# A change to a kernel

A Trainium2 kernel in raw Bass. Each change is traced through the code before it is run; then its result is given, and at the end why.

## The inputs

The reference program's inputs, by name, type and shape:

~~~text
dense_ctx: float32 [1024, 16]
ids: int32 [1024, 39]
tbl_0: float32 [1000, 16]
tbl_1: float32 [1250, 16]
tbl_2: float32 [1250, 16]
tbl_3: float32 [125000, 16]
tbl_4: float32 [12500, 16]
tbl_5: float32 [1000, 16]
tbl_6: float32 [125000, 16]
tbl_7: float32 [1250, 16]
tbl_8: float32 [125000, 16]
tbl_9: float32 [1000, 16]
tbl_10: float32 [12500, 16]
tbl_11: float32 [12500, 16]
tbl_12: float32 [125000, 16]
tbl_13: float32 [1000, 16]
tbl_14: float32 [125000, 16]
tbl_15: float32 [1250, 16]
tbl_16: float32 [12500, 16]
tbl_17: float32 [1000, 16]
tbl_18: float32 [1250, 16]
tbl_19: float32 [1000, 16]
tbl_20: float32 [1250, 16]
tbl_21: float32 [1000, 16]
tbl_22: float32 [125000, 16]
tbl_23: float32 [125000, 16]
tbl_24: float32 [1250, 16]
tbl_25: float32 [12500, 16]
tbl_26: float32 [1250, 16]
tbl_27: float32 [1000, 16]
tbl_28: float32 [1250, 16]
tbl_29: float32 [1000, 16]
tbl_30: float32 [1000, 16]
tbl_31: float32 [125000, 16]
tbl_32: float32 [1000, 16]
tbl_33: float32 [125000, 16]
tbl_34: float32 [1250, 16]
tbl_35: float32 [125000, 16]
tbl_36: float32 [12500, 16]
tbl_37: float32 [125000, 16]
tbl_38: float32 [1000, 16]
W_top1: float32 [272, 512]
b_top1: float32 [512]
W_top2: float32 [512, 256]
b_top2: float32 [256]
W_top3: float32 [256, 1]
L0_rec_w0: float32 [39, 39, 128]
L0_rec_w1: float32 [39, 64, 128]
L0_rec_w2: float32 [39, 64, 128]
L0_rec_b0: float32 [128]
L0_rec_b1: float32 [128]
L0_rec_b2: float32 [128]
~~~

## The kernel

This version passes the check below.

~~~python
from contextlib import ExitStack
import concourse.bass as bass
from concourse import mybir
F32 = mybir.dt.float32
F32R = mybir.dt.float32r
I32 = mybir.dt.int32
ALU = mybir.AluOpType
ACT = mybir.ActivationFunctionType
AX_X = mybir.AxisListType.X
P = 128
FIELDS = 39
DIM = 16
SHIFTS = FIELDS // 2 + 1
SPC = P // FIELDS
ROWS0 = SPC * FIELDS
CHUNKS0 = -(-SHIFTS // SPC)
XROWS = FIELDS + CHUNKS0 * SPC - 1
UNITS = 128
HALF = UNITS // 2
CHUNKS = (FIELDS + 1) // 2
N = 512
DPT = N // P
TPB = DIM // DPT
PAIRS = CHUNKS // 2
PAIRS0 = -(-CHUNKS0 // 2)
KINDS = {1: "UVPPUPVPVP", 0: "UUUU", 2: "UUVUPUVPUP"}
ORDER = (1, 0, 2)
EARLY_OUT = (0, 2, 3) + (4,) * PAIRS
SPLITS = {layer: len(kinds) - kinds.count("U") for layer, kinds in KINDS.items()}
PE_ORDER = {1: (0, 1, 2, 3, 4, 5, 6, 7, 8, 9), 2: (0, 1, 2, 3, 4, 5, 6, 7, 8, 9)}
WHOLE_SLOTS = 6
SPLIT_SLOTS = 4
GATHERS_AFTER = {1: (0, 1, 0, 0, 8), 2: (2, 2, 2)}
GATHERS_OF_TILE = (10, 10, 11, 8)
D2_AFTER = 6
XT_AFTER = 3
X1_AFTER = 2
TRANSPOSES_AFTER = 1
ADD_01_AFTER = 7
DEFER = 2
LOADS = 5
CPL = CHUNKS // LOADS
TWICE = 2
TOGETHER = TPB
D0_AFTER = 5
AHEAD = 2
WARM_UP = 28
class Tile:
    def __init__(self, first, turn=None):
        self.first, self.turn = first, turn
    def plus(self, n):
        return Tile(self.first + n, self.turn)
    def count(self, each, offset=0):
        fixed = each * self.first + offset
        return fixed if self.turn is None else self.turn * (each * TPB) + fixed
    def blocks(self, each=1, offset=0):
        fixed = each * (self.first // TPB) + offset
        return fixed if self.turn is None else self.turn * each + fixed
    def visits(self, ring, each=1, offset=0):
        fixed = each * (self.first // ring) + offset
        return fixed if self.turn is None else self.turn * (each * TPB // ring) + fixed
def wait(eng, semaphore, value):
    if not isinstance(value, int) or value > 0:
        eng.wait_ge(semaphore, value)
def build_kernel(nc, dense_ctx, ids, tables, W_top1, b_top1, W_top2, b_top2, W_top3,
                 w0, w1, w2, b0, b1, b2, y):
    B = ids.shape[0]
    BLOCKS = B // P
    TILES = BLOCKS * TPB
    CTX = dense_ctx.shape[1]
    T1 = W_top1.shape[1]
    T2 = W_top2.shape[1]
    M1, M2 = T1 // P, T2 // P
    LOOP0 = AHEAD
    TURNS = (TILES - 2 * AHEAD) // TPB
    WEIGHT_LOADS = 11
    x_rows = nc.dram_tensor("x_rows", (TILES, XROWS, N), F32, kind="Internal").ap()
    w0_k = nc.dram_tensor("w0_k", (FIELDS, XROWS, UNITS), F32, kind="Internal").ap()
    w0_h = nc.dram_tensor("w0_h", (XROWS, FIELDS, UNITS), F32, kind="Internal").ap()
    with ExitStack() as ctx:
        def sb(name, shape, dt=F32):
            return ctx.enter_context(nc.sbuf_tensor(name, shape, dt))
        def bank(name):
            return ctx.enter_context(nc.psum_tensor(name, [P, N], F32))
        def sem(name):
            return ctx.enter_context(nc.semaphore(name))
        ident = sb("ident", [P, P])
        w0s = sb("w0s", [P, CHUNKS0, UNITS])
        split_chunks = [(layer, 2 * j + i) for layer in (1, 2) for j in range(PAIRS)
                        for i in range(2) if KINDS[layer][j] != "U"]
        whole_chunks = [(layer, 2 * j + i) for layer in (1, 2) for j in range(PAIRS)
                        for i in range(2) if KINDS[layer][j] == "U"]
        w_whole = sb("w_whole", [P, len(whole_chunks), UNITS])
        w_head = sb("w_head", [P, len(split_chunks), UNITS], F32R)
        w_rest = sb("w_rest", [P, len(split_chunks), UNITS], F32R)
        bias = sb("bias", [P, 3])
        bias_t1 = sb("bias_t1", [P, M1])
        bias_t2 = sb("bias_t2", [P, M2])
        wt3 = sb("wt3", [P, M2])
        ctx_rows = sb("ctx_rows", [P, BLOCKS, CTX])
        idx_all = sb("idx_all", [P, BLOCKS, FIELDS], I32)
        idx = sb("idx", [P, FIELDS], I32)
        gathered = sb("gathered", [P, FIELDS, DIM])
        emb = sb("emb", [P, SPC, FIELDS * DIM])
        xt_and_ctx = sb("xt_and_ctx", [HALF + CTX, 2, N])
        xt = xt_and_ctx[0:FIELDS]
        ctx_t = xt_and_ctx[HALF:HALF + CTX].rearrange("p a n -> p (a n)")
        x_shift = sb("x_shift", [P, CHUNKS0, N])
        ring = sb("ring", [FIELDS, XROWS])
        selector = x_shift[0:FIELDS, 1:3, :].rearrange("p c n -> p (c n)")[:, 0:CHUNKS0 * ROWS0]
        selector = selector.rearrange("p (c q) -> p c q", q=ROWS0)
        x_rep = sb("x_rep", [P, LOADS + TWICE, CPL, N])
        whole = sb("whole", [P, WHOLE_SLOTS, 2, N])
        head = sb("head", [P, SPLIT_SLOTS, 2, N], F32R)
        rest = sb("rest", [P, SPLIT_SLOTS, 2, N], F32R)
        w0a, w0b = (whole[:, slot].rearrange("p a n -> p (a n)")[:, 0:CHUNKS0 * UNITS]
                    .rearrange("p (c s) -> p c s", s=UNITS) for slot in range(2))
        direct01 = sb("direct01", [P, P, DIM])
        direct2 = sb("direct2", [P, P, DIM])
        w_loaded = {layer: place.rearrange("p c n -> p (c n)")[:, 0:CHUNKS * UNITS]
                    .rearrange("p (c s) -> p c s", s=UNITS)
                    for layer, place in ((1, x_rep[:, LOADS:].rearrange("p g c n -> p (g c) n")),
                                         (2, whole[:, 2:5].rearrange("p w a n -> p (w a) n")))}
        flat = x_rep[:].rearrange("p g c n -> p (g c n)")
        at = [0]
        def in_x_rep(rows, size, first=0):
            at[0] += size
            return flat[first:first + rows, at[0] - size:at[0]]
        wt1 = in_x_rep(P, 2 * T1).rearrange("p (c m) -> p c m", c=2)
        wt1c = in_x_rep(CTX, T1, HALF)
        wt2 = in_x_rep(P, M1 * T2).rearrange("p (c m) -> p c m", c=M1)
        assert at[0] <= TWICE * CPL * N
        h1 = [x_shift[:, 0:M1, :], in_x_rep(P, M1 * N).rearrange("p (m n) -> p m n", m=M1)]
        h2 = in_x_rep(P, M2 * B).rearrange("p (m n) -> p m n", m=M2)
        y_row = in_x_rep(1, B)
        sum01 = sb("sum01", [P, B])
        sum2 = sb("sum2", [P, B])
        z = [bank("z_even"), bank("z_odd")]
        x0_bank = [bank("x0_even"), bank("x0_odd")]
        x12_banks = ctx.enter_context(nc.psum_tensor("x12_banks", [P, 2, N], F32))
        x1_bank, x2_bank = x12_banks[:, 0, :], x12_banks[:, 1, :]
        whole_psum = ctx.enter_context(nc.psum_tensor("whole_psum", [P, 2, N], F32))
        first_shift = [whole_psum, x12_banks, whole_psum, x12_banks]
        mlp = [whole_psum[:, 0, :], whole_psum[:, 1, :], x0_bank[0][:], x0_bank[1][:]]
        s_w0_ext = sem("w0_extended")
        s_w0_load = sem("w0_loaded")
        s_w0_zero = sem("w0_zeroed")
        s_w0 = sem("w0_ready")
        s_w12_zero = sem("w12_zeroed")
        s_w = sem("weights_loaded")
        s_ident0 = sem("ident_zeroed")
        s_ident = sem("ident_ready")
        s_ring = sem("ring_ready")
        s_first = sem("first_rows_copied")
        s_select = sem("first_shift_selected")
        s_ids = sem("ids_loaded")
        s_idx = sem("idx_ready")
        s_gather = sem("gather_landed")
        s_emb = sem("emb_ready")
        s_x0 = sem("x0_transposed")
        s_xt = sem("xt_ready")
        s_stored = sem("x_rows_stored")
        s_shift = sem("x_shift_loaded")
        s_rep = [sem(f"x_rep_loaded_{g}") for g in range(LOADS + TWICE)]
        s_prod = sem("products_made")
        s_head = sem("heads_made")
        s_rest_p = sem("rests_made_by_pool")
        s_rest_v = sem("rests_made_by_vector")
        s_used = sem("products_used")
        s_split_h = sem("weight_heads_made")
        s_split = sem("weights_split")
        s_wt = sem("top_weights_loaded")
        s_x1 = sem("x1_ready")
        s_x2 = sem("x2_ready")
        s_d01 = sem("direct01_ready")
        s_d2 = sem("direct2_ready")
        s_sum01 = sem("sum01_ready")
        s_sum2 = sem("sum2_ready")
        s_ctx_t = sem("ctx_transposed")
        s_ctx = sem("ctx_ready")
        s_mm = sem("mlp_bank_full")
        s_act = sem("mlp_bank_read")
        s_out = sem("y_stored")
        def before(t, layer, j, kinds="UPV"):
            def among(which, upto=None):
                return sum(kind in kinds for kind in KINDS[which][:upto])
            here = among(layer, j)
            if t.turn is None and t.first < 0:
                return here
            last = t.turn is None and t.first == TILES - 1
            for which in ORDER[:ORDER.index(layer)]:
                if not (which == 0 and last):
                    here += among(which)
            return t.count(sum(among(which) for which in ORDER), among(0) + here)
        def number(t, layer, j, kinds):
            return before(Tile(t.first), layer, j, kinds)
        def rep_place(t, g):
            return g + LOADS if g < TWICE and t.first % 2 else g
        def wait_rep(eng, t, g):
            eng.wait_ge(s_rep[rep_place(t, g)], t.visits(2, 32, 32) if g < TWICE else t.count(32, 32))
        run_order = [(step, layer, j) for step in range(-1, TILES) for layer in ORDER
                     if (step >= 0 or layer == 0) and (step < TILES - 1 or layer != 0)
                     for j in range(len(KINDS[layer]))]
        def earlier(t, layer, j, kinds, back):
            now = run_order.index((t.first, layer, j))
            found = [x for x in run_order[:now] if KINDS[x[1]][x[2]] in kinds]
            if len(found) < back:
                return None
            step, layer, j = found[-back]
            return Tile(step, t.turn), layer, j
        def kind_of(product):
            return KINDS[product[1]][product[2]]
        def wait_used(eng, product):
            t, layer, j = product
            place = j if layer == 0 else PE_ORDER[layer].index(j)
            eng.wait_ge(s_used, before(t, layer, 0) + place + 1)
        def wait_rest(eng, product):
            kind = kind_of(product)
            eng.wait_ge(s_rest_p if kind == "P" else s_rest_v, before(*product, kind) + 1)
        def split_slot(product):
            return number(*product, "PV") % SPLIT_SLOTS
        in_period = TPB * sum(kind in "UP" for kinds in KINDS.values() for kind in kinds)
        def ring_place(product):
            return number(*product, "UP") % in_period % WHOLE_SLOTS
        place_of = {(step, layer, j): ring_place((Tile(step), layer, j)) for step, layer, j in run_order
                    if KINDS[layer][j] in "UP"}
        def before_in_place(t, layer, j):
            now = run_order.index((t.first, layer, j))
            found = [x for x in run_order[:now] if place_of.get(x) == place_of[t.first, layer, j]]
            if not found:
                return None
            step, layer, j = found[-1]
            return Tile(step, t.turn), layer, j
        def whole_slot(product):
            return whole[:, ring_place(product)]
        def stage(t, layer):
            if t.turn is None and t.first < 0:
                return 0
            last = t.turn is None and t.first == TILES - 1
            return t.count(3, {1: 1, 0: 2, 2: 3}[layer] - (1 if last and layer == 2 else 0))
        def z_of(t, layer):
            return z[stage(Tile(t.first), layer) % 2]
        REPEATED = [[0, HALF], [2 * N, CPL], [1, N]]
        def source(row, first, pattern):
            return bass.AP(tensor=row.tensor, offset=row.offset + first * N, ap=pattern)
        def steps(eng, body, turns=TURNS):
            for t in range(-AHEAD, LOOP0):
                body(Tile(t))
            with eng.Fori(0, turns) as turn:
                for k in range(TPB):
                    body(Tile(LOOP0 + k, turn))
            for t in range(LOOP0 + turns * TPB, TILES):
                body(Tile(t))
        def has_layers12(t):
            return t.turn is not None or t.first >= 0
        def has_layer0(t):
            return t.turn is not None or -1 <= t.first < TILES - 1
        def has_transposes(t):
            return t.turn is not None or t.first < TILES - AHEAD
        mlp_jobs = [(layer, half, m) for half in range(B // N)
                    for layer, chunks in ((1, M1), (2, M2), (3, 1)) for m in range(chunks)]
        early_jobs = M1
        def mlp_bank(n):
            return mlp[2 + n % 2] if n < early_jobs else mlp[n % len(mlp)]
        def is_last(t):
            return t.turn is None and t.first == TILES - 1
        block = ctx.enter_context(nc.Block())
        @block.sync
        def _(sp):
            sp.dma_start(idx_all[:], ids.rearrange("(b p) f -> p b f", p=P)).then_inc(s_ids, 16)
            sp.dma_start(w0_k[:, 0:FIELDS, :], w0).then_inc(s_w0_ext, 16)
            sp.dma_start(w0_k[:, FIELDS:, :], w0[:, 0:XROWS - FIELDS, :]).then_inc(s_w0_ext, 16)
            sp.dma_start(w0_h[0:FIELDS, :, :], w0).then_inc(s_w0_ext, 16)
            sp.dma_start(w0_h[FIELDS:, :, :], w0[0:XROWS - FIELDS, :, :]).then_inc(s_w0_ext, 16)
            sp.wait_ge(s_w0_ext, 64)
            sp.wait_ge(s_w0_zero, 2)
            kf = w0_k.rearrange("h k s -> (h k) s")
            hf = w0_h.rearrange("h k s -> (h k) s")
            for r in range(SPC):
                n = CHUNKS0 - (SPC * (CHUNKS0 - 1) + r >= SHIFTS)
                rows = slice(FIELDS * r, FIELDS * (r + 1))
                sp.dma_start(w0a[rows, 0:n, :], bass.AP(
                    tensor=kf.tensor, offset=r * UNITS,
                    ap=[[(XROWS + 1) * UNITS, FIELDS], [SPC * UNITS, n], [1, UNITS]])).then_inc(s_w0_load, 16)
                c0 = 1 if r == 0 else 0
                sp.dma_start(w0b[rows, c0:n, :], bass.AP(
                    tensor=hf.tensor, offset=(SPC * c0 + r) * FIELDS * UNITS,
                    ap=[[(FIELDS + 1) * UNITS, FIELDS], [SPC * FIELDS * UNITS, n - c0],
                        [1, UNITS]])).then_inc(s_w0_load, 16)
            whole_rows = (CHUNKS - 1) * P
            sp.wait_ge(s_w12_zero, 2)
            for layer, w in ((1, w1), (2, w2)):
                rows = w.rearrange("h k s -> (h k) s")
                sp.dma_start(w_loaded[layer][:, 0:CHUNKS - 1, :],
                             rows[0:whole_rows].rearrange("(c p) s -> p c s", p=P)).then_inc(s_w, 16)
                sp.dma_start(w_loaded[layer][0:HALF, CHUNKS - 1, :], rows[whole_rows:]).then_inc(s_w, 16)
            for n, b in enumerate((b0, b1, b2)):
                sp.dma_start(bias[:, n:n + 1], b.rearrange("(s a) -> s a", a=1)).then_inc(s_w, 16)
            sp.dma_start(bias_t1[:], b_top1.rearrange("(m p) -> p m", p=P),
                         allow_slow_non_contiguous=True).then_inc(s_w, 16)
            sp.dma_start(bias_t2[:], b_top2.rearrange("(m p) -> p m", p=P),
                         allow_slow_non_contiguous=True).then_inc(s_w, 16)
            sp.dma_start(wt3[:], W_top3.rearrange("(c p) a -> p (c a)", p=P),
                         allow_slow_non_contiguous=True).then_inc(s_w, 16)
            sp.dma_start(ctx_rows[:], dense_ctx.rearrange("(b p) c -> p b c", p=P)).then_inc(s_w, 16)
            def load_rep(t, groups):
                nxt = t.plus(1)
                row = x_rows[nxt.count(1)] if nxt.turn is None else x_rows[bass.ds(nxt.count(1), 1)]
                for g in groups:
                    user = t.plus(-1) if g < TWICE else t
                    if user.turn is not None or user.first >= 0:
                        sp.wait_ge(s_prod, before(user, 2, (g + 1) * (CPL // 2)))
                    elif t.first == 0 and g == 0:
                        sp.wait_ge(s_split, 1)
                    place = rep_place(nxt, g)
                    sp.dma_start(x_rep[0:HALF, place], source(row, 2 * CPL * g, REPEATED)).then_inc(s_rep[place], 16)
            def body(t):
                first = has_layer0(t) and not has_layers12(t)
                if has_layer0(t):
                    load_rep(t, range(LOADS if first else TWICE))
                if has_transposes(t):
                    nxt = t.plus(AHEAD)
                    row = x_rows[nxt.count(1)] if nxt.turn is None else x_rows[bass.ds(nxt.count(1), 1)]
                    wait(sp, s_xt, nxt.count(1, 1))
                    now = xt[:, nxt.first % 2, :]
                    sp.dma_start(source(row, 0, [[N, FIELDS], [1, N]]), now).then_inc(s_stored, 16)
                    if has_layer0(t):
                        sp.wait_ge(s_prod, before(t, 0, PAIRS0))
                    sp.dma_start(source(row, FIELDS, [[N, XROWS - FIELDS], [1, N]]),
                                 now[0:XROWS - FIELDS, :]).then_inc(s_stored, 16)
                    wait(sp, s_stored, nxt.count(32, 32))
                    for r in range(SPC if has_layer0(t) else 0):
                        src = source(row, r, [[N, FIELDS], [SPC * N, CHUNKS0], [1, N]])
                        sp.dma_start(x_shift[FIELDS * r:FIELDS * (r + 1), :, :], src).then_inc(s_shift, 16)
                if has_layer0(t) and not first:
                    load_rep(t, range(TWICE, LOADS))
            steps(sp, body)
            sp.wait_ge(s_prod, before(Tile(TILES - 2), 2, PAIRS))
            sp.dma_start(wt1, W_top1[0:2 * P].rearrange("(c p) m -> p c m", p=P)).then_inc(s_wt, 16)
            sp.dma_start(wt1c, W_top1[2 * P:]).then_inc(s_wt, 16)
            sp.dma_start(wt2, W_top2.rearrange("(c p) m -> p c m", p=P)).then_inc(s_wt, 16)
            sp.wait_ge(s_w0_load, 16 * 2 * SPC)
            sp.wait_ge(s_out, 16)
        @block.gpsimd
        def _(pool):
            def new_indices(b):
                src = idx_all[:, b, :] if isinstance(b, int) else idx_all[:, bass.ds(b, 1), :]
                nc.gpsimd.tensor_copy(idx[:], src).then_inc(s_idx, 1)
            def gather(f):
                nc.gpsimd.indirect_dma_start(
                    gathered[:, f, :], None, tables[f],
                    bass.IndirectOffsetOnAxis(ap=idx[:, f:f + 1], axis=0)).then_inc(s_gather, 16)
            def rests(t, layer, fields, refill=None):
                split = [j for j, kind in enumerate(KINDS[layer]) if kind == "P"]
                for n, j in enumerate(split):
                    product = t, layer, j
                    if j == split[-1] and refill is not None:
                        refill()
                        refill = None
                    pool.wait_ge(s_head, before(t, layer, j, "PV") + 1)
                    nc.gpsimd.tensor_tensor(rest[:, split_slot(product)], whole_slot(product),
                                            head[:, split_slot(product)].bitcast(F32),
                                            ALU.subtract).then_inc(s_rest_p, 1)
                    for _ in range(GATHERS_AFTER[layer][n] if refill is None else 0):
                        if fields:
                            gather(fields.pop(0))
                while layer == 2 and fields:
                    gather(fields.pop(0))
            pool.wait_ge(s_ids, 16)
            new_indices(0)
            pool.wait_ge(s_idx, 1)
            for f in range(FIELDS):
                if f == FIELDS // 2:
                    pool.wait_ge(s_ident0, 1)
                    nc.gpsimd.affine_select(out=ident[:], in_=ident[:], compare_op=ALU.not_equal, fill=1.0,
                                            base=0, pattern=[[-1, P]], channel_multiplier=1).then_inc(s_ident, 1)
                gather(f)
            pool.wait_ge(s_emb, 1)
            new_indices(1)
            pool.wait_ge(s_idx, 2)
            early = list(range(FIELDS))
            for f in early[:13]:
                gather(f)
            del early[:13]
            def body(t):
                if not has_layers12(t):
                    return
                ahead = t.plus(AHEAD)
                k = ahead.first % TPB
                refill = None
                if t.turn is None and t.first < LOOP0:
                    fields = early[:13]
                    del early[:13]
                elif t.turn is None and ahead.blocks(1, 1) >= BLOCKS:
                    fields = []
                else:
                    first = sum(GATHERS_OF_TILE[:k])
                    fields = list(range(first, first + GATHERS_OF_TILE[k]))
                    if k == 0:
                        def refill():
                            pool.wait_ge(s_emb, ahead.blocks(1, 1))
                            new_indices(ahead.blocks(1, 1))
                            pool.wait_ge(s_idx, ahead.blocks(1, 2))
                rests(t, 1, fields, refill)
                rests(t, 2, fields)
            steps(pool, body, TURNS - 1)
        @block.scalar
        def _(act):
            act.wait_ge(s_w, 16 * WEIGHT_LOADS)
            for n, (layer, c) in enumerate(split_chunks):
                mm = nc.scalar.copy(w_head[:, n, :], w_loaded[layer][:, c, :])
            mm.then_inc(s_split_h, 1)
            act.wait_ge(s_ctx_t, 1)
            for half in range(B // N):
                nc.scalar.copy(ctx_t[:, half * N:(half + 1) * N], mlp[half][0:CTX, :]).then_inc(s_ctx, 1)
            def relu(out, z_rows, b):
                return nc.scalar.activation(out, z_rows, ACT.Relu, bias=b)
            def relu_by_sample(direct, t, z_rows, b):
                d = t.first % TPB * DPT
                return relu(direct[:, :, d:d + DPT].rearrange("p b d -> p d b"),
                            z_rows.rearrange("p (d b) -> p d b", d=DPT), b)
            def mlp_out(n):
                layer, half, m = mlp_jobs[n]
                full = mlp_bank(n)
                act.wait_ge(s_mm, n + 1)
                if layer == 1:
                    relu(h1[half][:, m, :], full, bias_t1[:, m:m + 1]).then_inc(s_act, 1)
                elif layer == 2:
                    relu(h2[:, m, half * N:(half + 1) * N], full, bias_t2[:, m:m + 1]).then_inc(s_act, 1)
                else:
                    nc.scalar.copy(y_row[:, half * N:(half + 1) * N], full[0:1, :]).then_inc(s_act, 1)
            def load_odd_rows(t, groups):
                nxt = t.plus(1)
                row = x_rows[nxt.count(1)] if nxt.turn is None else x_rows[bass.ds(nxt.count(1), 1)]
                act.wait_ge(s_stored, nxt.count(32, 32))
                for g in groups:
                    user = t.plus(-1) if g < TWICE else t
                    if user.turn is not None or user.first >= 0:
                        act.wait_ge(s_prod, before(user, 2, (g + 1) * (CPL // 2)))
                    place = rep_place(nxt, g)
                    act.dma_start(x_rep[HALF:P, place],
                                  source(row, 2 * CPL * g + 1, REPEATED)).then_inc(s_rep[place], 16)
            def heads(t, layer, upto=None, start=0, loads={}):
                split = [j for j, kind in enumerate(KINDS[layer]) if kind != "U"]
                for j in split[start:upto]:
                    product = t, layer, j
                    act.wait_ge(s_prod, before(t, layer, j) + 1)
                    last = earlier(t, layer, j, "PV", SPLIT_SLOTS)
                    if last is not None:
                        wait_used(act, last)
                    src = whole_slot(product) if kind_of(product) == "P" else whole_psum[:]
                    nc.scalar.copy(head[:, split_slot(product)], src).then_inc(s_head, 1)
                    if j in loads:
                        load_odd_rows(t, loads[j])
            def out_layer2(t):
                act.wait_ge(s_used, before(t, 2, PAIRS))
                if t.first % TOGETHER == 0:
                    wait(act, s_sum2, t.visits(TOGETHER))
                relu_by_sample(direct2, t, z_of(t, 2)[:], bias[:, 2:3]).then_inc(s_d2, 1)
            def transposed(t):
                nxt = t.plus(AHEAD)
                if nxt.first % TPB == 0:
                    act.wait_ge(s_gather, nxt.blocks(16 * FIELDS, 16 * FIELDS))
                    wait(act, s_x0, nxt.count(1))
                    nc.scalar.copy(emb[:], gathered[:].rearrange("p f d -> p (f d)").unsqueeze(1)
                                   .to_broadcast([P, SPC, FIELDS * DIM])).then_inc(s_emb, 1)
                act.wait_ge(s_x0, nxt.count(1, 1))
                wait(act, s_stored, nxt.count(32, -32))
                nc.scalar.copy(xt[:, nxt.first % 2, :],
                               x0_bank[nxt.first % 2][0:FIELDS, :]).then_inc(s_xt, 1)
            def out_layer1(t):
                zz = z_of(t, 1)
                act.wait_ge(s_used, before(t, 1, PAIRS))
                relu(x2_bank[0:HALF, :], zz[0:HALF, :], bias[0:HALF, 1:2]).then_inc(s_x2, 1)
                relu(x2_bank[HALF:P, :], zz[0:HALF, :], bias[0:HALF, 1:2]).then_inc(s_x2, 1)
                if t.first % TOGETHER == 0:
                    wait(act, s_sum01, t.visits(TOGETHER))
                relu_by_sample(direct01[HALF:P], t, zz[HALF:P, :], bias[HALF:P, 1:2]).then_inc(s_d01, 1)
            def next_x1(t):
                zz = z_of(t, 0)
                act.wait_ge(s_used, before(t, 0, PAIRS0))
                relu(x1_bank[0:HALF, :], zz[0:HALF, :], bias[0:HALF, 0:1]).then_inc(s_x1, 1)
                relu(x1_bank[HALF:P, :], zz[0:HALF, :], bias[0:HALF, 0:1]).then_inc(s_x1, 1)
            def next_direct(t):
                nxt = t.plus(1)
                if nxt.first % TOGETHER == 0:
                    wait(act, s_sum01, nxt.visits(TOGETHER))
                relu_by_sample(direct01[0:HALF], nxt, z_of(t, 0)[HALF:P, :], bias[HALF:P, 0:1]).then_inc(s_d01, 1)
            def body(t):
                if not has_layers12(t):
                    if has_transposes(t):
                        transposed(t)
                    if not has_layer0(t):
                        nc.scalar.copy(x_shift[0:ROWS0, 0, :], x0_bank[0][0:ROWS0, :]).then_inc(s_first, 1)
                    else:
                        load_odd_rows(t, range(LOADS))
                        next_x1(t)
                        next_direct(t)
                    return
                for n in range(SPLITS[1] + 1):
                    if n == D2_AFTER and (t.turn is not None or t.first > 0):
                        out_layer2(t.plus(-1))
                    if n == XT_AFTER and has_transposes(t):
                        transposed(t)
                    heads(t, 1, start=n, upto=n + 1, loads={1: [0], 2: [1]} if has_layer0(t) else {})
                out_layer1(t)
                for n in range(SPLITS[2] + 1):
                    if n == X1_AFTER and has_layer0(t):
                        next_x1(t)
                    if n == D0_AFTER and has_layer0(t):
                        next_direct(t)
                    if is_last(t):
                        for job in range(EARLY_OUT[n], EARLY_OUT[n + 1]):
                            mlp_out(job)
                    heads(t, 2, start=n, upto=n + 1, loads={6: [2], 7: [3], 9: [4]} if has_layer0(t) else {})
            steps(act, body)
            out_layer2(Tile(TILES - 1))
            for n in range(early_jobs, len(mlp_jobs)):
                mlp_out(n)
            act.wait_ge(s_act, len(mlp_jobs))
            act.dma_start(y.rearrange("b a -> a b"), y_row).then_inc(s_out, 16)
            act.wait_ge(s_out, 16)
        @block.vector
        def _(dve):
            for w in (w0a, w0b):
                nc.vector.memset(w, 0.0).then_inc(s_w0_zero, 1)
            for w in w_loaded.values():
                nc.vector.memset(w[HALF:P, CHUNKS - 1, :], 0.0).then_inc(s_w12_zero, 1)
            nc.vector.memset(ident[:], 0.0).then_inc(s_ident0, 1)
            dve.wait_ge(s_w0_load, 16 * 2 * SPC)
            nc.vector.tensor_tensor(w0s[0:ROWS0], w0a[0:ROWS0], w0b[0:ROWS0], ALU.add).then_inc(s_w0, 1)
            dve.wait_ge(s_w0, 1)
            dve.wait_ge(s_w, 16 * WEIGHT_LOADS)
            for n, (layer, c) in enumerate(whole_chunks):
                nc.vector.tensor_copy(w_whole[:, n, :], w_loaded[layer][:, c, :])
            dve.wait_ge(s_split_h, 1)
            for n, (layer, c) in enumerate(split_chunks):
                last = nc.vector.tensor_tensor(w_rest[:, n, :], w_loaded[layer][:, c, :],
                                               w_head[:, n, :].bitcast(F32), ALU.subtract)
            last.then_inc(s_split, 1)
            dve.wait_ge(s_ident, 1)
            nc.vector.tensor_copy(ring[:, 0:FIELDS], ident[0:FIELDS, 0:FIELDS]).then_inc(s_ring, 1)
            nc.vector.tensor_copy(ring[:, FIELDS:XROWS], ident[0:FIELDS, 0:XROWS - FIELDS]).then_inc(s_ring, 1)
            dve.wait_ge(s_ring, 2)
            windows = bass.AP(tensor=ring[:].tensor, offset=ring[:].offset,
                              ap=[list(ring[:].ap[0]), [SPC, CHUNKS0], [1, SPC], [1, FIELDS]])
            nc.vector.tensor_copy(selector.rearrange("p c (r h) -> p c r h", r=SPC), windows).then_inc(s_ring, 1)
            def product(t, layer, j, xk, x0, rows):
                now = t, layer, j
                if kind_of(now) == "V":
                    out = whole_psum
                    last = earlier(t, layer, j, "V", 1)
                    if last is not None:
                        wait_rest(dve, last)
                else:
                    out = whole_slot(now)
                    last = before_in_place(t, layer, j)
                    if last is not None and kind_of(last) == "U":
                        wait_used(dve, last)
                    elif last is not None:
                        wait_rest(dve, last)
                width = x0.shape[1]
                nc.vector.tensor_tensor(out[0:rows, 0:width, :],
                                        xk[0:rows, :].unsqueeze(1).to_broadcast([rows, width, N]),
                                        x0, ALU.mult).then_inc(s_prod, 1)
            def rest_of(product):
                dve.wait_ge(s_head, before(*product, "PV") + 1)
                nc.vector.tensor_tensor(rest[:, split_slot(product)], whole_psum[:],
                                        head[:, split_slot(product)].bitcast(F32),
                                        ALU.subtract).then_inc(s_rest_v, 1)
            def layer12(t, layer, xk, between):
                later = []
                for j in range(PAIRS):
                    if layer == 1 and (2 * j) % CPL == 0:
                        wait_rep(dve, t, 2 * j // CPL)
                    c = 2 * j % CPL
                    product(t, layer, j, xk, x_rep[:, rep_place(t, 2 * j // CPL), c:c + 2, :], P)
                    if KINDS[layer][j] == "V":
                        later.append(j)
                    if j in between:
                        between[j]()
                    while later and (later[0] <= j - DEFER or j == PAIRS - 1 or
                                     KINDS[layer][j + 1] == "V"):
                        rest_of((t, layer, later.pop(0)))
            def add_dims(out, direct, t, done):
                b = t.blocks()
                cols = out[:, b * P:(b + 1) * P] if t.turn is None else out[:, bass.ds(b * P, P)]
                nc.vector.tensor_reduce(cols, direct[:], AX_X, ALU.add).then_inc(done, 1)
            def add_layer2(t):
                dve.wait_ge(s_d2, t.count(1, 1))
                add_dims(sum2, direct2, t, s_sum2)
            def add_layers01(t):
                dve.wait_ge(s_d01, t.count(2, 2))
                add_dims(sum01, direct01, t, s_sum01)
            def body(t):
                if has_layers12(t):
                    dve.wait_ge(s_x1, t.count(2, 2))
                    layer12(t, 1, x1_bank, {})
                if has_layer0(t):
                    nxt = t.plus(1)
                    dve.wait_ge(s_xt, nxt.count(1, 1))
                    wait(dve, s_shift, nxt.count(16 * SPC))
                    for j in range(PAIRS0):
                        c = slice(2 * j, min(2 * j + 2, CHUNKS0))
                        if has_layers12(t):
                            product(t, 0, j, x0_bank[nxt.first % 2], x_shift[0:ROWS0, c, :], ROWS0)
                        else:
                            dve.wait_ge(s_first, 1)
                            dve.wait_ge(s_select, j + 1)
                            product(t, 0, j, x_shift[0:ROWS0, 0, :],
                                    first_shift[j][0:ROWS0, 0:c.stop - c.start, :], ROWS0)
                if has_layers12(t):
                    if t.first % TOGETHER == 0 and (t.turn is not None or t.first > 0):
                        add_layer2(t.plus(-1))
                    dve.wait_ge(s_x2, t.count(2, 2))
                    ends = t.first % TOGETHER == TOGETHER - 1
                    layer12(t, 2, x2_bank, {ADD_01_AFTER: lambda: add_layers01(t)} if ends else {})
            steps(dve, body)
            add_layer2(Tile(TILES - 1))
        @block.tensor
        def _(pe):
            pe.wait_ge(s_ident, 1)
            pe.wait_ge(s_w0, 1)
            pe.wait_ge(s_w, 16 * WEIGHT_LOADS)
            for b in range(BLOCKS):
                mm = nc.tensor.transpose(mlp[b * P // N][0:CTX, b * P % N:b * P % N + P],
                                         ctx_rows[:, b, :], ident[:])
            mm.then_inc(s_ctx_t, 1)
            pe.wait_ge(s_split_h, 1)
            for n in range(WARM_UP):
                nc.tensor.matmul(z[1][:], w_head[:, n % (N // UNITS), :], w_head[:, 0:N // UNITS, :].rearrange("p c s -> p (c s)"),
                                 start=True, stop=True)
            pe.wait_ge(s_split, 1)
            def select(j):
                for i in range(2 * j, min(2 * j + 2, CHUNKS0)):
                    mm = nc.tensor.matmul(first_shift[j][0:ROWS0, i - 2 * j, :], selector[:, i, :], xt[:, 0, :],
                                          start=True, stop=True)
                mm.then_inc(s_select, 1)
            def layer12(t, layer, j):
                zz = z_of(t, layer)
                now = t, layer, j
                if kind_of(now) == "U":
                    pe.wait_ge(s_prod, before(*now) + 1)
                    terms = [(w_whole[:, whole_chunks.index((layer, 2 * j + i)), :], whole_slot(now)[:, i, :])
                             for i in range(2)]
                else:
                    wait_rest(pe, now)
                    terms = []
                    for i in range(2):
                        n = split_chunks.index((layer, 2 * j + i))
                        hd, rs = head[:, split_slot(now), i, :], rest[:, split_slot(now), i, :]
                        terms += [(w_rest[:, n, :], hd), (w_head[:, n, :], hd), (w_head[:, n, :], rs)]
                for i, (w, x) in enumerate(terms):
                    mm = nc.tensor.matmul(zz[:], w, x, start=(j == PE_ORDER[layer][0] and i == 0),
                                          stop=(j == PE_ORDER[layer][-1] and i == len(terms) - 1))
                mm.then_inc(s_used, 1)
            def mlp_job(n):
                layer, half, m = mlp_jobs[n]
                cols = slice(half * N, (half + 1) * N)
                units = slice(m * P, (m + 1) * P)
                out = mlp_bank(n)
                if layer == 1:
                    terms = [(wt1c[:, units], ctx_t[:, cols]), (wt1[:, 0, units], sum01[:, cols]),
                             (wt1[:, 1, units], sum2[:, cols])]
                    if m == 0:
                        pe.wait_ge(s_sum01, TILES // TOGETHER * (half + 1) // (B // N))
                        pe.wait_ge(s_sum2, TILES // TOGETHER * (half + 1) // (B // N))
                elif layer == 2:
                    terms = [(wt2[:, c, units], h1[half][:, c, :]) for c in range(M1)]
                else:
                    terms = [(wt3[:, c:c + 1], h2[:, c, cols]) for c in range(M2)]
                    out = out[0:1, :]
                inputs_done = mlp_jobs.index((layer - 1, half, 0)) + (M1, M2)[layer - 2] if layer > 1 else 0
                needed = max(n + 1 - (2 if n < early_jobs else len(mlp)), inputs_done)
                if needed > 0:
                    pe.wait_ge(s_act, needed)
                for i, (w, x) in enumerate(terms):
                    mm = nc.tensor.matmul(out, w, x, start=(i == 0), stop=(i == len(terms) - 1))
                mm.then_inc(s_mm, 1)
            def layer0(t, j):
                pe.wait_ge(s_prod, before(t, 0, j) + 1)
                for i in range(2 * j, min(2 * j + 2, CHUNKS0)):
                    mm = nc.tensor.matmul(z_of(t, 0)[:], w0s[0:ROWS0, i, :],
                                          whole_slot((t, 0, j))[0:ROWS0, i - 2 * j, :],
                                          start=(i == 0), stop=(i == CHUNKS0 - 1))
                mm.then_inc(s_used, 1)
            def body(t):
                if has_layers12(t):
                    wait(pe, s_d01, t.count(2, 1))
                    for j in PE_ORDER[1][:TRANSPOSES_AFTER]:
                        layer12(t, 1, j)
                if has_transposes(t):
                    nxt = t.plus(AHEAD)
                    if nxt.first % TPB == 0:
                        wait(pe, s_emb, nxt.blocks(1, 1))
                    if has_layers12(t):
                        pe.wait_ge(s_prod, before(t.plus(-1), 0, PAIRS0))
                    out = x0_bank[nxt.first % 2]
                    for i in range(DPT):
                        d = nxt.first % TPB * DPT + i
                        rows = emb[:].rearrange("p r (f d) -> p (r f) d", d=DIM)[:, :, d]
                        mm = nc.tensor.transpose(out[0:ROWS0, i * P:(i + 1) * P], rows, ident[:])
                    mm.then_inc(s_x0, 1)
                if has_layers12(t):
                    for j in PE_ORDER[1][TRANSPOSES_AFTER:]:
                        layer12(t, 1, j)
                if has_layer0(t):
                    if has_layers12(t):
                        wait(pe, s_d2, t.count(1))
                    if not has_layers12(t):
                        pe.wait_ge(s_ring, 3)
                        pe.wait_ge(s_xt, 1)
                        pe.wait_ge(s_ctx, 2)
                        for j in range(2):
                            select(j)
                    for j in range(PAIRS0):
                        layer0(t, j)
                        if not has_layers12(t) and j + 2 < PAIRS0:
                            select(j + 2)
                if has_layers12(t):
                    if has_layer0(t):
                        wait(pe, s_d01, t.count(2, 2))
                    else:
                        pe.wait_ge(s_ctx, 2)
                        pe.wait_ge(s_wt, 48)
                        for n in range(early_jobs):
                            mlp_job(n)
                        wait(pe, s_d2, t.count(1))
                    for j in PE_ORDER[2]:
                        layer12(t, 2, j)
            steps(pe, body)
            for n in range(early_jobs, len(mlp_jobs)):
                mlp_job(n)
def kernel(**inputs):
    import numpy as np
    import concourse.bacc as bacc
    from concourse.bass_utils import run_bass_kernel_spmd
    tables = [f"tbl_{f}" for f in range(FIELDS)]
    rest = ["W_top1", "b_top1", "W_top2", "b_top2", "W_top3",
            "L0_rec_w0", "L0_rec_w1", "L0_rec_w2", "L0_rec_b0", "L0_rec_b1", "L0_rec_b2"]
    nc = bacc.Bacc("TRN2", target_bir_lowering=False, num_devices=1)
    arrays, aps = {}, {}
    for name in ["dense_ctx", "ids"] + tables + rest:
        a = np.ascontiguousarray(inputs[name])
        arrays["in_" + name] = a
        aps[name] = nc.dram_tensor("in_" + name, a.shape, mybir.dt.from_np(a.dtype), kind="ExternalInput").ap()
    y = nc.dram_tensor("y", (inputs["ids"].shape[0], 1), F32, kind="ExternalOutput").ap()
    build_kernel(nc, aps["dense_ctx"], aps["ids"], [aps[t] for t in tables], *[aps[n] for n in rest], y)
    result = run_bass_kernel_spmd(nc, [arrays], core_ids=[0])
    return result.results[0]["y"]
~~~

## The check

Each version is built for the chip and then run in the instruction-level simulator with its race detector on. The run must end, and the outputs must be finite and agree with the reference within bounds. A version can fail by a data race, a semaphore race, a deadlock, NaN or inf, wrong values, a read of memory that it has not written, or a refusal by the build. The simulator fills memory that was never written with NaN and refuses most reads of bytes that still belong to an earlier tile.

## Change 1, to the kernel above

~~~diff
--- before.py
+++ after.py
@@ -44,7 +44,8 @@
 TOGETHER = TPB
 D0_AFTER = 5
 AHEAD = 2
-WARM_UP = 28
+WARM_UP = 16
+GATHERS_FIRST = 34
 class Tile:
     def __init__(self, first, turn=None):
         self.first, self.turn = first, turn
@@ -155,6 +156,7 @@
         s_select = sem("first_shift_selected")
         s_ids = sem("ids_loaded")
         s_idx = sem("idx_ready")
+        s_gather_first = sem("first_gathers_landed")
         s_gather = sem("gather_landed")
         s_emb = sem("emb_ready")
         s_x0 = sem("x0_transposed")
@@ -346,10 +348,10 @@
             def new_indices(b):
                 src = idx_all[:, b, :] if isinstance(b, int) else idx_all[:, bass.ds(b, 1), :]
                 nc.gpsimd.tensor_copy(idx[:], src).then_inc(s_idx, 1)
-            def gather(f):
+            def gather(f, landed=s_gather):
                 nc.gpsimd.indirect_dma_start(
                     gathered[:, f, :], None, tables[f],
-                    bass.IndirectOffsetOnAxis(ap=idx[:, f:f + 1], axis=0)).then_inc(s_gather, 16)
+                    bass.IndirectOffsetOnAxis(ap=idx[:, f:f + 1], axis=0)).then_inc(landed, 16)
             def rests(t, layer, fields, refill=None):
                 split = [j for j, kind in enumerate(KINDS[layer]) if kind == "P"]
                 for n, j in enumerate(split):
@@ -374,7 +376,7 @@
                     pool.wait_ge(s_ident0, 1)
                     nc.gpsimd.affine_select(out=ident[:], in_=ident[:], compare_op=ALU.not_equal, fill=1.0,
                                             base=0, pattern=[[-1, P]], channel_multiplier=1).then_inc(s_ident, 1)
-                gather(f)
+                gather(f, s_gather_first if f < GATHERS_FIRST else s_gather)
             pool.wait_ge(s_emb, 1)
             new_indices(1)
             pool.wait_ge(s_idx, 2)
@@ -460,7 +462,9 @@
             def transposed(t):
                 nxt = t.plus(AHEAD)
                 if nxt.first % TPB == 0:
-                    act.wait_ge(s_gather, nxt.blocks(16 * FIELDS, 16 * FIELDS))
+                    if nxt.turn is None and nxt.first == 0:
+                        act.wait_ge(s_gather_first, 16 * GATHERS_FIRST)
+                    act.wait_ge(s_gather, nxt.blocks(16 * FIELDS, 16 * (FIELDS - GATHERS_FIRST)))
                     wait(act, s_x0, nxt.count(1))
                     nc.scalar.copy(emb[:], gathered[:].rearrange("p f d -> p (f d)").unsqueeze(1)
                                    .to_broadcast([P, SPC, FIELDS * DIM])).then_inc(s_emb, 1)
@@ -627,9 +631,10 @@
                                          ctx_rows[:, b, :], ident[:])
             mm.then_inc(s_ctx_t, 1)
             pe.wait_ge(s_split_h, 1)
+            pe.wait_ge(s_gather_first, 16 * GATHERS_FIRST)
             for n in range(WARM_UP):
-                nc.tensor.matmul(z[1][:], w_head[:, n % (N // UNITS), :], w_head[:, 0:N // UNITS, :].rearrange("p c s -> p (c s)"),
-                                 start=True, stop=True)
+                nc.tensor.matmul(z[1][:], w_head[:, n % (N // UNITS), :],
+                                 w_head[:, 0:N // UNITS, :].rearrange("p c s -> p (c s)"), start=True, stop=True)
             pe.wait_ge(s_split, 1)
             def select(j):
                 for i in range(2 * j, min(2 * j + 2, CHUNKS0)):
~~~

### Trace

1. The hunks in order.
   - Constants: `WARM_UP` 28 to 16, and a new `GATHERS_FIRST = 34`.
   - A new semaphore `s_gather_first`.
   - `gather(f, landed=s_gather)` increments the semaphore it is given.
   - The prologue loop of block 0 passes `s_gather_first` for f < 34, else `s_gather`.
   - `transposed(t)` on scalar: an extra wait for block 0 only, and the offset of the `s_gather` wait goes from 16*39 to 16*5.
   - Tensor: a wait on `s_gather_first` before the warm-up, and the warm-up matmul line is rewrapped.
   - Touched buffers: `gathered`, `idx`, `emb`, `w_head`, and bank `z[1]`. No shape changes.

2. Semaphore supply. The kernel had about forty single names plus seven in `s_rep`, and one is added. Of the 256 hardware semaphores that the Trainium skill's architecture overview gives per NeuronCore, some are reserved. The name `s_gather_first` is defined before the engine blocks that close over it, and the default `landed=s_gather` is evaluated inside the gpsimd block, after `s_gather` exists. This is in order.

3. Increments by block. Block 0: f = 0..33 gives 34 * 16 = 544 on `s_gather_first`. f = 34..38 gives 5 * 16 = 80 on `s_gather`. Block 1: `early` holds 39 fields, 13 in the prologue, 13 at t = 0 and 13 at t = 1, all through `gather(fields.pop(0))` or `gather(f)` with the default. That adds 624, for a total of 704. Each later block has 10 + 10 + 11 + 8 = 39 fields, so 624 more.

4. Do the scalar waits match?
   - t = -2: `nxt` is Tile(0), turn None, so the new branch is taken: wait 544 on the first semaphore. Then `nxt.blocks(624, 80)` = 80.
   - t = 2 in the loop at turn 0: `nxt` is Tile(4, turn), so `blocks` = turn * 624 + 624 + 80 = 704 at turn 0. This is exactly blocks 0 and 1.
   - Turn 1: 1328 = 80 + 2 * 624, which is block 2.
   - Last turn: TURNS = (TILES - 4) / 4 = BLOCKS - 1, so turn BLOCKS - 2 waits for 80 + 624 * (BLOCKS - 1). That is the final total.

   In the loop the Python condition `nxt.turn is None` is false, and `nxt.first` is 4 there anyway, so the extra wait is not emitted again and none is needed. In the tail, t = TILES - 2 and TILES - 1 have no transposes. The values are exact throughout.

5. Could different increments meet a wait? The skill's DMA page warns that intermediate values do not tell which transfers landed, and that a later DMA's early completions can fill a count. For the wait at 80: the gathers of block 1 are issued only after `pool.wait_ge(s_emb, 1)`, and `s_emb` is incremented by the copy behind both waits. So only the five gathers can supply the 80, and only the 34 can supply the 544; both counts are complete. For the wait at 704: gathers of block 2 follow `refill`, which waits for `s_emb` at `ahead.blocks(1, 1)` = 2 for t = 2. That increment comes after the wait at 704. But can some gather of block 2 precede `refill`? At k == 0, layer 1's split P products call gathers only where `refill is None`, so none is issued until `refill` has run. No foreign increment can fill a count.

6. Memory of the gathers. `gathered[:, f, :]` for all 39 fields is read by the `emb` copy after both waits, so every write of block 0 is ordered before the read. Rewriting by block 1 is behind `s_emb` >= 1. `idx` is overwritten by `new_indices(1)`, also behind `s_emb` >= 1. Since scalar waited on both semaphores, the offset reads of all 39 gathers are ordered too. The line `act.wait_ge(s_gather_first, 16 * GATHERS_FIRST)` waits for the first 34 columns, and the wait at 80 for the other five.

7. Other readers of `s_gather`. The printed code has no other wait on `s_gather` than the one in `transposed`. No stale count of 624 is left behind.

8. Can the new tensor wait lock up? PE reaches it after `s_ident`, `s_w0`, `s_w`, the context transposes with `s_ctx_t`, and `s_split_h`.
   - The 34 gathers need `s_ids` from the first SP load, `s_idx` from Pool itself, and at f = 19 `s_ident0`, which is the vector memset of `ident` that comes before any vector wait.
   - None of these depends on PE after the context transposes.
   - `s_split_h` comes from scalar after `s_w` alone.
   - Scalar's `s_ctx_t` wait is met before PE's new wait.
   - Vector waits for `s_w0_load`, `s_w`, `s_split_h` and `s_ident`, none of which PE supplies.

   So 544 is always reached. PE then meets `s_split` as before. No cycle is formed.

9. Is the PE wait racing with later increments or a clear? `s_gather_first` stops at 544 and nothing lowers it. A monotone wait by a second engine at the final value is unambiguous.

10. The warm-up. n runs 0..15, so `n % (N // UNITS)` is 0..3. The moving operand is `w_head[:, 0:4, :]` flattened to 512 columns, the stationary one is 128 columns, both float32r. The output is one full bank, `z[1]`, with `start=True, stop=True`. The expression is identical after rewrapping. All of `w_head` is written before `s_split_h`: the increment sits on the last scalar copy, and the skill's PSUM page calls the ScalarE queue strict FIFO.

11. Does anything depend on 28 warm-up matmuls? Their results are read by nothing. `z[1]` is next used at stage 1, t = 0 layer 1, whose first matmul has `start` true for j == 0 and i == 0 and overwrites the whole bank. Layer 0 at t = -1 has stage 0, thus `z[0]`. Scalar reads `z[1]` only behind `s_used`. No semaphore is incremented by the warm-up, so no count shifts.

12. Does delaying PE expose anything? `select` still waits for `s_ring` 3, `s_xt` 1 and `s_ctx` 2, and `whole_psum` is written by it only after the context rows are read. The transposes at t = -2 wait for `s_emb` 1. These orders are semaphores and do not rest on PE's timing.

13. Weighing. The riskiest new access is the copy of `gathered` into `emb` for block 0, because its completion is now split over two semaphores. `act.wait_ge(s_gather_first, 16 * GATHERS_FIRST)` together with the wait at 80 closes it, and the later counts 80 + 624 * b match exactly. The tensor wait has no path back to PE. No fault was found, so the forecast is that the version passes.

Verdict before the run: it passes the check (chance of passing: 96 in 100).

### Result

The version passed the check. It also gave the right result on a Trainium2 chip.

## Why change 1 passed

A near version failed with a semaphore race:

~~~text
SemaphoreRace: PE (I-2850) waits for semaphore $113 gather_landed >= 560, which can be met by Pool (I-437) (incremented it to 16), Pool (I-440) (incremented it to 32), Pool (I-443) (incremented it to 48), Pool (I-446) (incremented it to 64), Pool (I-449) (incremented it to 80), Pool (I-452) (incremented it to 96), Pool (I-455) (incremented it to 112), Pool (I-458) (incremented it to 128), Pool (I-461) (incremented it to 144), Pool (I-464) (incremented it to 160), Pool (I-467) (incremented it to 176), Pool (I-470) (incremented it to 192), Pool (I-473) (incremented it to 208), Pool (I-476) (incremented it to 224), Pool (I-479) (incremented it to 240), Pool (I-482) (incremented it to 256), Pool [cut]
~~~

From that version to this one:

~~~diff
--- before.py
+++ after.py
@@ -46,4 +46,5 @@
 AHEAD = 2
 WARM_UP = 16
+GATHERS_FIRST = 34
 class Tile:
     def __init__(self, first, turn=None):
@@ -156,4 +157,5 @@
         s_ids = sem("ids_loaded")
         s_idx = sem("idx_ready")
+        s_gather_first = sem("first_gathers_landed")
         s_gather = sem("gather_landed")
         s_emb = sem("emb_ready")
@@ -347,8 +349,8 @@
                 src = idx_all[:, b, :] if isinstance(b, int) else idx_all[:, bass.ds(b, 1), :]
                 nc.gpsimd.tensor_copy(idx[:], src).then_inc(s_idx, 1)
-            def gather(f):
+            def gather(f, landed=s_gather):
                 nc.gpsimd.indirect_dma_start(
                     gathered[:, f, :], None, tables[f],
-                    bass.IndirectOffsetOnAxis(ap=idx[:, f:f + 1], axis=0)).then_inc(s_gather, 16)
+                    bass.IndirectOffsetOnAxis(ap=idx[:, f:f + 1], axis=0)).then_inc(landed, 16)
             def rests(t, layer, fields, refill=None):
                 split = [j for j, kind in enumerate(KINDS[layer]) if kind == "P"]
@@ -375,5 +377,5 @@
                     nc.gpsimd.affine_select(out=ident[:], in_=ident[:], compare_op=ALU.not_equal, fill=1.0,
                                             base=0, pattern=[[-1, P]], channel_multiplier=1).then_inc(s_ident, 1)
-                gather(f)
+                gather(f, s_gather_first if f < GATHERS_FIRST else s_gather)
             pool.wait_ge(s_emb, 1)
             new_indices(1)
@@ -461,5 +463,7 @@
                 nxt = t.plus(AHEAD)
                 if nxt.first % TPB == 0:
-                    act.wait_ge(s_gather, nxt.blocks(16 * FIELDS, 16 * FIELDS))
+                    if nxt.turn is None and nxt.first == 0:
+                        act.wait_ge(s_gather_first, 16 * GATHERS_FIRST)
+                    act.wait_ge(s_gather, nxt.blocks(16 * FIELDS, 16 * (FIELDS - GATHERS_FIRST)))
                     wait(act, s_x0, nxt.count(1))
                     nc.scalar.copy(emb[:], gathered[:].rearrange("p f d -> p (f d)").unsqueeze(1)
@@ -628,8 +632,8 @@
             mm.then_inc(s_ctx_t, 1)
             pe.wait_ge(s_split_h, 1)
-            pe.wait_ge(s_gather, 16 * (FIELDS - 4))
+            pe.wait_ge(s_gather_first, 16 * GATHERS_FIRST)
             for n in range(WARM_UP):
-                nc.tensor.matmul(z[1][:], w_head[:, n % (N // UNITS), :], w_head[:, 0:N // UNITS, :].rearrange("p c s -> p (c s)"),
-                                 start=True, stop=True)
+                nc.tensor.matmul(z[1][:], w_head[:, n % (N // UNITS), :],
+                                 w_head[:, 0:N // UNITS, :].rearrange("p c s -> p (c s)"), start=True, stop=True)
             pe.wait_ge(s_split, 1)
             def select(j):
~~~

The easiest place to break was the tensor engine's new wait before the warm-up. It must come part-way through block 0's 39 gathers, yet no mixture of gathers may satisfy it. In the near version it was `pe.wait_ge(s_gather, 16 * (FIELDS - 4))`, that is 560 = 16 * 35, while all 39 gathers increment `gather_landed` towards 624. The message says that wait "can be met by" a long list of Pool increments.

The DMA page supplies the reason: each gather's 16 is posted as single increments by engines that finish independently, so an intermediate count does not identify which transfers landed. The rule rests on the message and that page.

Here `gather(f, s_gather_first if f < GATHERS_FIRST else s_gather)` gives the first 34 gathers their own semaphore. Its final value is 34 * 16 = 544, exactly what PE waits for, so all 34 must be complete. Scalar waits for the same 544 and for 5 * 16 = 80 on `s_gather` before copying `gathered`. Block 1's gathers stand behind `pool.wait_ge(s_emb, 1)`, so they cannot supply the 80. Later waits are 80 + 624 * b, which match the remaining increments.

The warm-up reads `w_head`, not `gathered`. Whether the near version's early wait would harm a chip result was not run.

The trace in hindsight. The forecast was right. Steps 5 and 9 decided it: 544 is the last value `s_gather_first` reaches, and only the five remaining gathers can supply 80. Steps 3 and 4 recount correctly: 80 + 624 = 704, then 1328, and the last turn gives 80 + 624 * (BLOCKS - 1). Step 8's path to 544 also holds, since nothing it needs depends on PE after the context transposes. The result settles, for the simulator, the two-semaphore split and the absence of a cycle; the chip run was given separately as right. No step rested on left-out lines.

To carry over. When a wait is added part-way through a series of DMAs on one semaphore, check that its value is one that only the complete set of DMAs issued so far can reach; otherwise order the later DMAs after the wait or after the increments that it counts, or give the counted DMAs a separate semaphore whose final value it is and recount every later wait on the original one.
